# A change to a kernel

A Trainium2 kernel in Tile for eight cores. Each change is traced through the code before it is run; then its result is given, and at the end why.

## The inputs

From the reference program:

~~~python
kernel_name = 'mk_decoder_postln_d1_seqx_r8_a3f4e9'
~~~

The reference program's inputs, by name, type and shape, before any split over the cores:

~~~text
x: bfloat16 [4, 256, 256]
ctx_2048: bfloat16 [4, 256, 256]
L0_attn_Wq1: bfloat16 [256, 128]
L0_attn_Wq2: bfloat16 [128, 512]
L0_attn_Wk1: bfloat16 [256, 128]
L0_attn_Wk2: bfloat16 [128, 512]
L0_attn_Wv: bfloat16 [256, 512]
L0_attn_Wo: bfloat16 [512, 256]
L0_attn_norm_w: bfloat16 [512]
L0_ffn_w_gate: bfloat16 [1024, 256]
L0_ffn_w_up: bfloat16 [1024, 256]
L0_ffn_w_down: bfloat16 [256, 1024]
~~~

## The kernel

This version passes the check below.

~~~python
from concourse import bass, mybir
BF = mybir.dt.bfloat16
F32 = mybir.dt.float32
ACT = mybir.ActivationFunctionType
ALU = mybir.AluOpType
AX = mybir.AxisListType
def input_shard_spec():
    return {
        "x": (("core_a", "core_b"), None, None),
        "ctx_2048": (("core_a", "core_b"), "hbm", None),
    }
def kernel(tc, ins, outs):
    nc = tc.nc
    x, ctx = ins["x"], ins["ctx_2048"]
    out = outs[0]
    pid = nc.partition_id()
    half = pid % 2
    with (
        tc.sbuf_pool(name="const", bufs=1) as cp,
        tc.sbuf_pool(name="w", bufs=1) as wp,
        tc.sbuf_pool(name="act", bufs=1) as ap,
        tc.psum_pool(name="pt", bufs=2) as pt,
        tc.psum_pool(name="pm", bufs=6) as pm,
    ):
        def psT(name):
            return pt.tile([128, 1024], BF, name=name, tag="t")
        def psM(name):
            return pm.tile([128, 512], F32, name=name, tag="m")
        xs = wp.tile([128, 2, 256], BF, name="xs")
        xo = wp.tile([128, 256], BF, name="xo")
        cx = wp.tile([128, 256], BF, name="cx")
        wk1 = wp.tile([128, 2, 128], BF, name="wk1")
        wk2 = wp.tile([128, 512], BF, name="wk2")
        wq1 = wp.tile([128, 2, 128], BF, name="wq1")
        wq2 = wp.tile([128, 512], BF, name="wq2")
        wv = wp.tile([128, 2, 512], BF, name="wv")
        wo = wp.tile([128, 4, 256], BF, name="wo")
        nw = wp.tile([128, 4], BF, name="nw")
        wg = wp.tile([128, 8, 256], BF, name="wg")
        wu = wp.tile([128, 8, 256], BF, name="wu")
        wd = wp.tile([128, 2, 1024], BF, name="wd")
        nc.sync.dma_start(out=xs[:], in_=x[0].rearrange("(t p) d -> p t d", p=128))
        nc.scalar.dma_start(out=wk1[:], in_=ins["L0_attn_Wk1"].rearrange("(p c) h -> p c h", c=2))
        nc.sync.dma_start(out=wk2[:], in_=ins["L0_attn_Wk2"][:, :])
        nc.scalar.dma_start(out=wv[:], in_=ins["L0_attn_Wv"].rearrange("(p c) h -> p c h", c=2))
        nc.sync.dma_start(out=wq1[:], in_=ins["L0_attn_Wq1"].rearrange("(p c) h -> p c h", c=2))
        nc.sync.dma_start(out=wq2[:], in_=ins["L0_attn_Wq2"][:, :])
        nc.sync.dma_start(out=xo[:], in_=x[0, bass.ds(half * 128, 128), :])
        nc.scalar.dma_start(out=wo[:], in_=ins["L0_attn_Wo"].rearrange("(t p) d -> p t d", p=128))
        with nc.allow_non_contiguous_dma(reason="tiny"):
            nc.scalar.dma_start(out=nw[:], in_=ins["L0_attn_norm_w"].rearrange("(t p) -> p t", p=128))
        nc.sync.dma_start(out=cx[:], in_=ctx[0])
        nc.sync.dma_start(out=wg[:], in_=ins["L0_ffn_w_gate"].rearrange("(j p) d -> p j d", p=128))
        nc.scalar.dma_start(out=wu[:], in_=ins["L0_ffn_w_up"].rearrange("(j p) d -> p j d", p=128))
        nc.sync.dma_start(out=wd[:], in_=ins["L0_ffn_w_down"].rearrange("(c p) h -> p c h", p=128))
        ident = cp.tile([128, 128], BF, name="ident")
        nc.gpsimd.memset(ident[:], 1.0)
        nc.gpsimd.affine_select(
            out=ident[:], in_=ident[:], pattern=[[-1, 128]], compare_op=ALU.is_equal,
            fill=0.0, base=0, channel_multiplier=1,
        )
        q25 = cp.tile([128, 1], F32, name="q25")
        nc.vector.memset(q25[:], 0.25)
        ones1 = cp.tile([128, 1], BF, name="ones1")
        nc.vector.memset(ones1[:], 1.0)
        ones32 = cp.tile([128, 32], BF, name="ones32")
        nc.vector.memset(ones32[:], 1.0)
        mxp = cp.tile([128, 2, 4, 32], BF, name="mxp")
        nc.vector.memset(mxp[:], 0.0)
        sel = cp.tile([128, 128], BF, name="sel")
        nc.vector.memset(sel[:], 0.0)
        for h in range(4):
            nc.vector.memset(sel[32 * h : 32 * h + 1, :], 1.0)
        ptx = psT("ptx")
        xT = ap.tile([128, 2, 256], BF, name="xT")
        ptv = ptx[:].rearrange("p (c r) -> p c r", c=4)
        xsv = xs[:].rearrange("p t (d c) -> p t c d", c=2)
        for c in range(2):
            for t in range(2):
                nc.tensor.transpose(ptv[:, c, t * 128 : t * 128 + 128], xsv[:, t, c, :], ident[:])
            nc.vector.tensor_copy(xT[:, c, :], ptv[:, c, :])
        pu = psM("pu")
        for c in range(2):
            nc.tensor.matmul(pu[:, 0:256], wk1[:, c, :], xT[:, c, :], start=c == 0, stop=c == 1)
        uk = ap.tile([128, 256], BF, name="uk")
        nc.vector.tensor_copy(uk[:], pu[:, 0:256])
        t2 = ap.tile([128, 4, 256], F32, name="t2")
        t1 = ap.tile([128, 4, 256], F32, name="t1")
        aa = ap.tile([128, 4, 256], F32, name="aa")
        bb = ap.tile([128, 4, 256], F32, name="bb")
        hh = ap.tile([128, 4, 256], BF, name="hh")
        praw, pv = [], []
        for g in range(2):
            pr = psM("pr")
            for j in range(2):
                nc.tensor.matmul(pr[:, j * 256 : j * 256 + 256], wk2[:, (2 * g + j) * 128 : (2 * g + j + 1) * 128], uk[:], start=True, stop=True)
            nc.scalar.activation(t1[:, 2 * g : 2 * g + 2, :].rearrange("p a b -> p (a b)"), pr[:], ACT.Tanh, scale=0.5)
            nc.scalar.activation(t2[:, 2 * g : 2 * g + 2, :].rearrange("p a b -> p (a b)"), t1[:, 2 * g : 2 * g + 2, :].rearrange("p a b -> p (a b)"), ACT.Tanh, bias=q25[:], scale=0.25)
            pvt = psM("pvt")
            for j in range(2):
                for c in range(2):
                    nc.tensor.matmul(pvt[:, j * 256 : j * 256 + 256], wv[:, c, (2 * g + j) * 128 : (2 * g + j + 1) * 128], xT[:, c, :], start=c == 0, stop=c == 1)
            pv.append(pvt)
        puq = psM("puq")
        xoT = ap.tile([128, 2, 128], BF, name="xoT")
        ptq = psT("ptq")
        xov = xo[:].rearrange("p (d c) -> p c d", c=2)
        for c in range(2):
            nc.tensor.transpose(ptq[:, c * 128 : c * 128 + 128], xov[:, c, :], ident[:])
        nc.vector.tensor_copy(xoT[:].rearrange("p a b -> p (a b)"), ptq[:, 0:256])
        for c in range(2):
            nc.tensor.matmul(puq[:, 0:128], wq1[:, c, :], xoT[:, c, :], start=c == 0, stop=c == 1)
        uq = ap.tile([128, 128], BF, name="uq")
        nc.vector.tensor_copy(uq[:], puq[:, 0:128])
        pq = psM("pq")
        for j in range(4):
            nc.tensor.matmul(pq[:, j * 128 : j * 128 + 128], wq2[:, j * 128 : j * 128 + 128], uq[:], start=True, stop=True)
        tq = ap.tile([128, 512], F32, name="tq")
        nc.scalar.activation(tq[:], pq[:], ACT.Tanh, scale=0.5)
        q2 = ap.tile([128, 4, 128], BF, name="q2")
        nc.vector.scalar_tensor_tensor(q2[:].rearrange("p a b -> p (a b)"), tq[:], 1.0, pq[:], op0=ALU.add, op1=ALU.mult)
        for g in range(2):
            s = slice(2 * g, 2 * g + 2)
            f = lambda t: t[:, s, :].rearrange("p a b -> p (a b)")
            nc.vector.scalar_tensor_tensor(f(bb), f(t2), -1.0, pv[g][:], op0=ALU.add, op1=ALU.mult)
            nc.vector.tensor_scalar(f(aa), f(t2), 0.5, 0.5, op0=ALU.mult, op1=ALU.add)
            for j in (2 * g, 2 * g + 1):
                nc.vector.tensor_tensor_scan(hh[:, j, :], aa[:, j, :], bb[:, j, :], 0.0, op0=ALU.mult, op1=ALU.add)
        oT = ap.tile([128, 4, 128], BF, name="oT")
        sq = ap.tile([128, 4, 128], BF, name="sq")
        nc.vector.tensor_mul(oT[:], q2[:], hh[:, :, bass.ds(half * 128, 128)])
        nc.scalar.activation(sq[:], oT[:], ACT.Square)
        nwf = ap.tile([128, 4], F32, name="nwf")
        nc.vector.tensor_scalar_mul(nwf[:], nw[:], -1.0)
        wos = ap.tile([128, 4, 256], BF, name="wos")
        for j in range(4):
            nc.vector.tensor_scalar_mul(wos[:, j, :], wo[:, j, :], nwf[:, j : j + 1])
        py = psM("py")
        ps = psM("ps")
        for j in range(4):
            nc.tensor.matmul(py[:, 0:256], oT[:, j, :], wos[:, j, :], start=j == 0, stop=j == 3)
        for j in range(4):
            nc.tensor.matmul(ps[:, 0:1], sq[:, j, :], ones1[:], start=j == 0, stop=j == 3)
        I32 = mybir.dt.int32
        def rsqrt_of(name, src, scale, eps):
            V = ap.tile([128, 1], F32, name=name + "V")
            y = ap.tile([128, 1], F32, name=name + "y")
            t = ap.tile([128, 1], F32, name=name + "t")
            if scale is None:
                nc.vector.tensor_scalar(V[:], src, eps, 0.5, op0=ALU.add, op1=ALU.mult)
            else:
                nc.vector.tensor_scalar(V[:], src, 0.5 * scale, 0.5 * eps, op0=ALU.mult, op1=ALU.add)
            nc.vector.tensor_scalar(y[:].bitcast(I32), V[:].bitcast(I32), -0.5, float(0x5F3759DF - (1 << 22)), op0=ALU.mult, op1=ALU.add)
            for _ in range(2):
                nc.vector.tensor_scalar(t[:], y[:], y[:], V[:], op0=ALU.mult, op1=ALU.mult)
                nc.vector.tensor_scalar(y[:], t[:], -1.5, y[:], op0=ALU.add, op1=ALU.mult)
            return y
        def layernorm(name, src, dst):
            st = ap.tile([128, 6], F32, name=name + "st")
            mv = ap.tile([128, 2], F32, name=name + "mv")
            nc.vector.bn_stats(st[:], src)
            nc.vector.bn_aggr(mv[:], st[:])
            r = rsqrt_of(name + "r", mv[:, 1:2], None, 1e-5)
            nc.vector.tensor_scalar(dst, src, mv[:, 0:1], r[:], op0=ALU.subtract, op1=ALU.mult)
        rs = rsqrt_of("rs", ps[:, 0:1], 1.0 / 512, 16e-6)
        x1p = ap.tile([128, 256], F32, name="x1p")
        nc.vector.scalar_tensor_tensor(x1p[:], py[:, 0:256], rs[:], xo[:], op0=ALU.mult, op1=ALU.add)
        x1 = ap.tile([128, 256], BF, name="x1")
        layernorm("l1", x1p[:], x1[:])
        ptc = psT("ptc")
        cT = ap.tile([128, 2, 128], BF, name="cT")
        for c in range(2):
            nc.tensor.transpose(ptc[:, c * 128 : c * 128 + 128], cx[:, c * 128 : c * 128 + 128], ident[:])
        nc.vector.tensor_copy(cT[:].rearrange("p a b -> p (a b)"), ptc[:, 0:256])
        for h in range(4):
            r = slice(32 * h, 32 * h + 32)
            pqk = psM("pqk")
            for mc in range(2):
                nc.tensor.matmul(pqk[:, mc * 256 : mc * 256 + 256], x1[r, mc * 128 : mc * 128 + 128], cx[r, :], start=True, stop=True)
            nc.vector.tensor_reduce(mxp[:, :, h, 0], pqk[:].rearrange("p (a b) -> p a b", a=2), axis=AX.X, op=ALU.max, negate=True)
        ptm = psT("ptm")
        for mc in range(2):
            nc.tensor.transpose(ptm[:, mc * 128 : mc * 128 + 128], mxp[:, mc].rearrange("p a b -> p (a b)"), ident[:])
        nmT = ap.tile([128, 256], BF, name="nmT")
        nc.vector.tensor_copy(nmT[:], ptm[:, 0:256])
        sc = 1.0 / float(32 ** 0.5)
        Es = []
        for h in range(4):
            r = slice(32 * h, 32 * h + 32)
            pkt = psM("pkt")
            for n in range(2):
                nc.tensor.matmul(pkt[:, n * 256 : n * 256 + 256], cx[r, n * 128 : n * 128 + 128], x1[r, :], start=True, stop=False)
                nc.tensor.matmul(pkt[:, n * 256 : n * 256 + 256], sel[r, :], nmT[r, :], start=False, stop=True)
            E = ap.tile([128, 512], BF, name="E%d" % h)
            nc.scalar.activation(E[:], pkt[:], ACT.Exp, scale=sc)
            Es.append(E)
        pnd = psM("pnd")
        pdn = psM("pdn")
        for h in range(4):
            r = slice(32 * h, 32 * h + 32)
            for n in range(2):
                nc.tensor.matmul(pnd[r, 0:256], cT[:, n, r], Es[h][:, n * 256 : n * 256 + 256], start=n == 0, stop=n == 1, tile_position=(0, 32 * h))
            for n in range(2):
                nc.tensor.matmul(pdn[r, 0:256], ones32[:], Es[h][:, n * 256 : n * 256 + 256], start=n == 0, stop=n == 1, tile_position=(0, 32 * h))
        rd = ap.tile([128, 256], F32, name="rd")
        nc.vector.reciprocal(rd[:], pdn[:, 0:256])
        x2p = ap.tile([128, 256], F32, name="x2p")
        nc.vector.tensor_mul(x2p[:], pnd[:, 0:256], rd[:])
        nc.vector.tensor_add(x2p[:], x2p[:], x1[:])
        x2 = ap.tile([128, 256], BF, name="x2")
        layernorm("l2", x2p[:], x2[:])
        wgT = ap.tile([128, 2, 8, 128], BF, name="wgT")
        wuT = ap.tile([128, 2, 8, 128], BF, name="wuT")
        wdT = ap.tile([128, 8, 256], BF, name="wdT")
        k = 0
        for c in range(2):
            for src, dst in ((wg, wgT), (wu, wuT)):
                p = psT("pw")
                for j in range(8):
                    nc.tensor.transpose(p[:, j * 128 : j * 128 + 128], src[:, j, c * 128 : c * 128 + 128], ident[:])
                nc.scalar.copy(dst[:, c].rearrange("p a b -> p (a b)"), p[:])
        for g in range(2):
            p = psT("pw")
            pv4 = p[:].rearrange("p (j d) -> p j d", j=4)
            for j in range(4):
                for c in range(2):
                    jj = 4 * g + j
                    nc.tensor.transpose(pv4[:, j, c * 128 : c * 128 + 128], wd[:, c, jj * 128 : jj * 128 + 128], ident[:])
            nc.scalar.copy(wdT[:, 4 * g : 4 * g + 4, :], pv4)
        ptx2 = psT("ptx2")
        x2T = ap.tile([128, 2, 128], BF, name="x2T")
        for c in range(2):
            nc.tensor.transpose(ptx2[:, c * 128 : c * 128 + 128], x2[:, c * 128 : c * 128 + 128], ident[:])
        nc.vector.tensor_copy(x2T[:].rearrange("p a b -> p (a b)"), ptx2[:, 0:256])
        gd = ap.tile([128, 8, 128], BF, name="gd")
        py2 = psM("py2")
        for g in range(2):
            pg, pu2 = psM("pg"), psM("pu2")
            for j in range(4):
                for c in range(2):
                    nc.tensor.matmul(pg[:, j * 128 : j * 128 + 128], wgT[:, c, 4 * g + j, :], x2T[:, c, :], start=c == 0, stop=c == 1)
            for j in range(4):
                for c in range(2):
                    nc.tensor.matmul(pu2[:, j * 128 : j * 128 + 128], wuT[:, c, 4 * g + j, :], x2T[:, c, :], start=c == 0, stop=c == 1)
            tg = ap.tile([128, 512], F32, name="tg%d" % g)
            nc.scalar.activation(tg[:], pg[:], ACT.Tanh, scale=0.5)
            sg = ap.tile([128, 512], F32, name="sg%d" % g)
            nc.vector.scalar_tensor_tensor(sg[:], tg[:], 1.0, pg[:], op0=ALU.add, op1=ALU.mult)
            nc.vector.tensor_mul(gd[:, 4 * g : 4 * g + 4, :].rearrange("p a b -> p (a b)"), sg[:], pu2[:])
        for j in range(8):
            nc.tensor.matmul(py2[:, 0:256], gd[:, j, :], wdT[:, j, :], start=j == 0, stop=j == 7)
        x3p = ap.tile([128, 256], F32, name="x3p")
        nc.vector.scalar_tensor_tensor(x3p[:], py2[:, 0:256], 0.5, x2[:], op0=ALU.mult, op1=ALU.add)
        mine = ap.tile([128, 256], BF, name="mine")
        layernorm("l3", x3p[:], mine[:])
        every = ap.tile([128, 8, 256], BF, name="every")
        with tc.collective(replica_groups=[list(range(8))], shared_outs=[every[:]], sems=1) as cc:
            (recv,) = cc.sems
            inc = cc.remote_dma_broadcast_einops(every[:], mine[:], remote_sem=recv, repeat="R p f -> S p R f")
            cc.wait_inc(recv, inc, acquire=[every[:]])
        nc.sync.dma_start(out=out.rearrange("b n d -> (b n) d").rearrange("(r p) d -> p r d", p=128), in_=every[:])
~~~

## The check

Each version is built for the chip and then run in the instruction-level simulator with its race detector on. The run must end, and the outputs must be finite and agree with the reference within bounds. A version can fail by a data race, a semaphore race, a deadlock, NaN or inf, wrong values, a read of memory that it has not written, or a refusal by the build. The simulator fills memory that was never written with NaN and refuses most reads of bytes that still belong to an earlier tile. Tile gives a tile its slot at its first write; tiles of one tag take their slots in the order in which the code first writes them, while other ready work may be reordered; a deadlock over slots is found when the kernel is built.

## Change 1, to the kernel above

~~~diff
--- before.py
+++ after.py
@@ -13,21 +13,23 @@
     nc = tc.nc
     x, ctx = ins["x"], ins["ctx_2048"]
     out = outs[0]
+    nc.scalar.preload_act_table_set("sigmoid_and_others")
     pid = nc.partition_id()
     half = pid % 2
     with (
-        tc.sbuf_pool(name="const", bufs=1) as cp,
         tc.sbuf_pool(name="w", bufs=1) as wp,
         tc.sbuf_pool(name="act", bufs=1) as ap,
         tc.psum_pool(name="pt", bufs=2) as pt,
-        tc.psum_pool(name="pm", bufs=6) as pm,
+        tc.psum_pool(name="ph", bufs=8) as ph,
+        tc.psum_pool(name="pb", bufs=2) as pb,
     ):
         def psT(name):
             return pt.tile([128, 1024], BF, name=name, tag="t")
-        def psM(name):
-            return pm.tile([128, 512], F32, name=name, tag="m")
+        def psH(name):
+            return ph.tile([128, 256], F32, name=name, tag="h")
+        def psB(name):
+            return pb.tile([128, 512], F32, name=name, tag="b")
         xs = wp.tile([128, 2, 256], BF, name="xs")
-        xo = wp.tile([128, 256], BF, name="xo")
         cx = wp.tile([128, 256], BF, name="cx")
         wk1 = wp.tile([128, 2, 128], BF, name="wk1")
         wk2 = wp.tile([128, 512], BF, name="wk2")
@@ -40,141 +42,152 @@
         wu = wp.tile([128, 8, 256], BF, name="wu")
         wd = wp.tile([128, 2, 1024], BF, name="wd")
         nc.sync.dma_start(out=xs[:], in_=x[0].rearrange("(t p) d -> p t d", p=128))
-        nc.scalar.dma_start(out=wk1[:], in_=ins["L0_attn_Wk1"].rearrange("(p c) h -> p c h", c=2))
+        nc.sync.dma_start(out=wk1[:], in_=ins["L0_attn_Wk1"].rearrange("(p c) h -> p c h", c=2))
         nc.sync.dma_start(out=wk2[:], in_=ins["L0_attn_Wk2"][:, :])
-        nc.scalar.dma_start(out=wv[:], in_=ins["L0_attn_Wv"].rearrange("(p c) h -> p c h", c=2))
         nc.sync.dma_start(out=wq1[:], in_=ins["L0_attn_Wq1"].rearrange("(p c) h -> p c h", c=2))
+        nc.sync.dma_start(out=wv[:], in_=ins["L0_attn_Wv"].rearrange("(p c) h -> p c h", c=2))
         nc.sync.dma_start(out=wq2[:], in_=ins["L0_attn_Wq2"][:, :])
-        nc.sync.dma_start(out=xo[:], in_=x[0, bass.ds(half * 128, 128), :])
-        nc.scalar.dma_start(out=wo[:], in_=ins["L0_attn_Wo"].rearrange("(t p) d -> p t d", p=128))
-        with nc.allow_non_contiguous_dma(reason="tiny"):
-            nc.scalar.dma_start(out=nw[:], in_=ins["L0_attn_norm_w"].rearrange("(t p) -> p t", p=128))
+        nc.sync.dma_start(out=wo[:], in_=ins["L0_attn_Wo"].rearrange("(t p) d -> p t d", p=128))
         nc.sync.dma_start(out=cx[:], in_=ctx[0])
-        nc.sync.dma_start(out=wg[:], in_=ins["L0_ffn_w_gate"].rearrange("(j p) d -> p j d", p=128))
-        nc.scalar.dma_start(out=wu[:], in_=ins["L0_ffn_w_up"].rearrange("(j p) d -> p j d", p=128))
-        nc.sync.dma_start(out=wd[:], in_=ins["L0_ffn_w_down"].rearrange("(c p) h -> p c h", p=128))
-        ident = cp.tile([128, 128], BF, name="ident")
+        ident = wp.tile([128, 128], BF, name="ident")
         nc.gpsimd.memset(ident[:], 1.0)
         nc.gpsimd.affine_select(
             out=ident[:], in_=ident[:], pattern=[[-1, 128]], compare_op=ALU.is_equal,
             fill=0.0, base=0, channel_multiplier=1,
         )
-        q25 = cp.tile([128, 1], F32, name="q25")
-        nc.vector.memset(q25[:], 0.25)
-        ones1 = cp.tile([128, 1], BF, name="ones1")
+        xT = ap.tile([128, 2, 257], BF, name="xT")
+        nc.vector.memset(xT[:, :, 0:1], 0.0)
+        with nc.allow_non_contiguous_dma(reason="tiny"):
+            nc.gpsimd.dma_start(out=nw[:], in_=ins["L0_attn_norm_w"].rearrange("(t p) -> p t", p=128))
+        nc.gpsimd.dma_start(out=wg[:], in_=ins["L0_ffn_w_gate"].rearrange("(j p) d -> p j d", p=128))
+        nc.gpsimd.dma_start(out=wu[:], in_=ins["L0_ffn_w_up"].rearrange("(j p) d -> p j d", p=128))
+        nc.gpsimd.dma_start(out=wd[:], in_=ins["L0_ffn_w_down"].rearrange("(c p) h -> p c h", p=128))
+        ones1 = wp.tile([128, 1], BF, name="ones1")
         nc.vector.memset(ones1[:], 1.0)
-        ones32 = cp.tile([128, 32], BF, name="ones32")
-        nc.vector.memset(ones32[:], 1.0)
-        mxp = cp.tile([128, 2, 4, 32], BF, name="mxp")
+        onesv = wp.tile([128, 128], BF, name="onesv")
+        nc.vector.memset(onesv[:], 1.0 / 256)
+        mxp = wp.tile([128, 2, 4, 32], BF, name="mxp")
         nc.vector.memset(mxp[:], 0.0)
-        sel = cp.tile([128, 128], BF, name="sel")
+        sel = wp.tile([128, 128], BF, name="sel")
         nc.vector.memset(sel[:], 0.0)
         for h in range(4):
             nc.vector.memset(sel[32 * h : 32 * h + 1, :], 1.0)
-        ptx = psT("ptx")
-        xT = ap.tile([128, 2, 256], BF, name="xT")
-        ptv = ptx[:].rearrange("p (c r) -> p c r", c=4)
+        cTo = wp.tile([128, 2, 4, 33], BF, name="cTo")
+        nc.vector.memset(cTo[:, :, :, 32:33], 1.0)
+        CM = wp.tile([128, 2, 256], BF, name="CM")
+        nc.vector.memset(CM[:], -1.0 / 256)
         xsv = xs[:].rearrange("p t (d c) -> p t c d", c=2)
         for c in range(2):
+            ptx = psT("ptx")
             for t in range(2):
-                nc.tensor.transpose(ptv[:, c, t * 128 : t * 128 + 128], xsv[:, t, c, :], ident[:])
-            nc.vector.tensor_copy(xT[:, c, :], ptv[:, c, :])
-        pu = psM("pu")
-        for c in range(2):
-            nc.tensor.matmul(pu[:, 0:256], wk1[:, c, :], xT[:, c, :], start=c == 0, stop=c == 1)
+                nc.tensor.transpose(ptx[:, t * 128 : t * 128 + 128], xsv[:, t, c, :], ident[:])
+            if c == 0:
+                nc.vector.tensor_copy(xT[:, c, 1:257], ptx[:, 0:256])
+            else:
+                nc.scalar.copy(xT[:, c, 1:257], ptx[:, 0:256])
+        own = bass.ds(half * 128 + 1, 128)
+        puk, puq = psH("puk"), psH("puq")
+        for c in range(2):
+            nc.tensor.matmul(puk[:], wk1[:, c, :], xT[:, c, 1:257], start=c == 0, stop=c == 1)
         uk = ap.tile([128, 256], BF, name="uk")
-        nc.vector.tensor_copy(uk[:], pu[:, 0:256])
-        t2 = ap.tile([128, 4, 256], F32, name="t2")
-        t1 = ap.tile([128, 4, 256], F32, name="t1")
+        nc.vector.tensor_copy(uk[:], puk[:])
+        for c in range(2):
+            nc.tensor.matmul(puq[:, 0:128], wq1[:, c, :], xT[:, c, own], start=c == 0, stop=c == 1)
+        uq = ap.tile([128, 128], BF, name="uq")
+        nc.scalar.copy(uq[:], puq[:, 0:128])
+        xd = ap.tile([128, 2, 256], BF, name="xd")
+        nc.gpsimd.tensor_sub(xd[:], xT[:, :, 0:256], xT[:, :, 1:257])
+        s1 = ap.tile([128, 4, 256], F32, name="s1")
         aa = ap.tile([128, 4, 256], F32, name="aa")
-        bb = ap.tile([128, 4, 256], F32, name="bb")
         hh = ap.tile([128, 4, 256], BF, name="hh")
-        praw, pv = [], []
-        for g in range(2):
-            pr = psM("pr")
-            for j in range(2):
-                nc.tensor.matmul(pr[:, j * 256 : j * 256 + 256], wk2[:, (2 * g + j) * 128 : (2 * g + j + 1) * 128], uk[:], start=True, stop=True)
-            nc.scalar.activation(t1[:, 2 * g : 2 * g + 2, :].rearrange("p a b -> p (a b)"), pr[:], ACT.Tanh, scale=0.5)
-            nc.scalar.activation(t2[:, 2 * g : 2 * g + 2, :].rearrange("p a b -> p (a b)"), t1[:, 2 * g : 2 * g + 2, :].rearrange("p a b -> p (a b)"), ACT.Tanh, bias=q25[:], scale=0.25)
-            pvt = psM("pvt")
-            for j in range(2):
-                for c in range(2):
-                    nc.tensor.matmul(pvt[:, j * 256 : j * 256 + 256], wv[:, c, (2 * g + j) * 128 : (2 * g + j + 1) * 128], xT[:, c, :], start=c == 0, stop=c == 1)
-            pv.append(pvt)
-        puq = psM("puq")
-        xoT = ap.tile([128, 2, 128], BF, name="xoT")
-        ptq = psT("ptq")
-        xov = xo[:].rearrange("p (d c) -> p c d", c=2)
-        for c in range(2):
-            nc.tensor.transpose(ptq[:, c * 128 : c * 128 + 128], xov[:, c, :], ident[:])
-        nc.vector.tensor_copy(xoT[:].rearrange("p a b -> p (a b)"), ptq[:, 0:256])
-        for c in range(2):
-            nc.tensor.matmul(puq[:, 0:128], wq1[:, c, :], xoT[:, c, :], start=c == 0, stop=c == 1)
-        uq = ap.tile([128, 128], BF, name="uq")
-        nc.vector.tensor_copy(uq[:], puq[:, 0:128])
-        pq = psM("pq")
+        def gate1(j):
+            pr = psH("pr")
+            nc.tensor.matmul(pr[:], wk2[:, j * 128 : j * 128 + 128], uk[:], start=True, stop=True)
+            nc.scalar.activation(s1[:, j, :], pr[:], ACT.Sigmoid)
+        def gate2(j):
+            nc.scalar.activation(aa[:, j, :], s1[:, j, :], ACT.Sigmoid)
+        gate1(0)
+        gate2(0)
+        gate1(1)
+        gate2(1)
+        pv = psB("pv")
+        for j in range(4):
+            for c in range(2):
+                nc.tensor.matmul(pv[:, j * 128 : j * 128 + 128], wv[:, c, j * 128 : j * 128 + 128], xT[:, c, own], start=c == 0, stop=c == 1)
+        vo = ap.tile([128, 4, 128], BF, name="vo")
+        nc.vector.tensor_copy(vo[:].rearrange("p a b -> p (a b)"), pv[:])
+        pdv = []
+        def dv(j):
+            p = psH("pdv")
+            for c in range(2):
+                nc.tensor.matmul(p[:], wv[:, c, j * 128 : j * 128 + 128], xd[:, c, :], start=c == 0, stop=c == 1)
+            pdv.append(p)
+        def scan(j):
+            nc.vector.tensor_tensor_scan(hh[:, j, :], pdv[j][:], aa[:, j, :], 0.0, op0=ALU.add, op1=ALU.mult)
+        dv(0)
+        dv(1)
+        pq = psB("pq")
         for j in range(4):
             nc.tensor.matmul(pq[:, j * 128 : j * 128 + 128], wq2[:, j * 128 : j * 128 + 128], uq[:], start=True, stop=True)
-        tq = ap.tile([128, 512], F32, name="tq")
-        nc.scalar.activation(tq[:], pq[:], ACT.Tanh, scale=0.5)
+        scan(0)
+        sgq = ap.tile([128, 4, 128], BF, name="sgq")
+        nc.scalar.activation(sgq[:].rearrange("p a b -> p (a b)"), pq[:], ACT.Sigmoid)
+        gate1(2)
+        gate2(2)
+        gate1(3)
+        gate2(3)
+        nc.scalar.preload_act_table_set("natural_log_exp_and_others")
+        dv(2)
+        dv(3)
+        scan(1)
         q2 = ap.tile([128, 4, 128], BF, name="q2")
-        nc.vector.scalar_tensor_tensor(q2[:].rearrange("p a b -> p (a b)"), tq[:], 1.0, pq[:], op0=ALU.add, op1=ALU.mult)
-        for g in range(2):
-            s = slice(2 * g, 2 * g + 2)
-            f = lambda t: t[:, s, :].rearrange("p a b -> p (a b)")
-            nc.vector.scalar_tensor_tensor(f(bb), f(t2), -1.0, pv[g][:], op0=ALU.add, op1=ALU.mult)
-            nc.vector.tensor_scalar(f(aa), f(t2), 0.5, 0.5, op0=ALU.mult, op1=ALU.add)
-            for j in (2 * g, 2 * g + 1):
-                nc.vector.tensor_tensor_scan(hh[:, j, :], aa[:, j, :], bb[:, j, :], 0.0, op0=ALU.mult, op1=ALU.add)
+        nc.vector.tensor_mul(q2[:].rearrange("p a b -> p (a b)"), sgq[:].rearrange("p a b -> p (a b)"), pq[:])
+        scan(2)
+        scan(3)
+        nwf = ap.tile([128, 4], F32, name="nwf")
+        nc.gpsimd.tensor_copy(nwf[:], nw[:])
+        wos = ap.tile([128, 4, 256], BF, name="wos")
+        for j in range(4):
+            nc.gpsimd.tensor_scalar_mul(wos[:, j, :], wo[:, j, :], nwf[:, j : j + 1])
+        hv = ap.tile([128, 4, 128], BF, name="hv")
         oT = ap.tile([128, 4, 128], BF, name="oT")
         sq = ap.tile([128, 4, 128], BF, name="sq")
-        nc.vector.tensor_mul(oT[:], q2[:], hh[:, :, bass.ds(half * 128, 128)])
-        nc.scalar.activation(sq[:], oT[:], ACT.Square)
-        nwf = ap.tile([128, 4], F32, name="nwf")
-        nc.vector.tensor_scalar_mul(nwf[:], nw[:], -1.0)
-        wos = ap.tile([128, 4, 256], BF, name="wos")
-        for j in range(4):
-            nc.vector.tensor_scalar_mul(wos[:, j, :], wo[:, j, :], nwf[:, j : j + 1])
-        py = psM("py")
-        ps = psM("ps")
-        for j in range(4):
-            nc.tensor.matmul(py[:, 0:256], oT[:, j, :], wos[:, j, :], start=j == 0, stop=j == 3)
+        py, ps = psH("py"), psH("ps")
+        for j in range(4):
+            e = nc.vector if j == 3 else nc.gpsimd
+            e.tensor_add(hv[:, j, :], hh[:, j, bass.ds(half * 128, 128)], vo[:, j, :])
+            e.tensor_mul(oT[:, j, :], q2[:, j, :], hv[:, j, :])
+            nc.scalar.activation(sq[:, j, :], oT[:, j, :], ACT.Square)
         for j in range(4):
             nc.tensor.matmul(ps[:, 0:1], sq[:, j, :], ones1[:], start=j == 0, stop=j == 3)
-        I32 = mybir.dt.int32
-        def rsqrt_of(name, src, scale, eps):
-            V = ap.tile([128, 1], F32, name=name + "V")
-            y = ap.tile([128, 1], F32, name=name + "y")
-            t = ap.tile([128, 1], F32, name=name + "t")
-            if scale is None:
-                nc.vector.tensor_scalar(V[:], src, eps, 0.5, op0=ALU.add, op1=ALU.mult)
-            else:
-                nc.vector.tensor_scalar(V[:], src, 0.5 * scale, 0.5 * eps, op0=ALU.mult, op1=ALU.add)
-            nc.vector.tensor_scalar(y[:].bitcast(I32), V[:].bitcast(I32), -0.5, float(0x5F3759DF - (1 << 22)), op0=ALU.mult, op1=ALU.add)
-            for _ in range(2):
-                nc.vector.tensor_scalar(t[:], y[:], y[:], V[:], op0=ALU.mult, op1=ALU.mult)
-                nc.vector.tensor_scalar(y[:], t[:], -1.5, y[:], op0=ALU.add, op1=ALU.mult)
-            return y
-        def layernorm(name, src, dst):
-            st = ap.tile([128, 6], F32, name=name + "st")
-            mv = ap.tile([128, 2], F32, name=name + "mv")
-            nc.vector.bn_stats(st[:], src)
-            nc.vector.bn_aggr(mv[:], st[:])
-            r = rsqrt_of(name + "r", mv[:, 1:2], None, 1e-5)
-            nc.vector.tensor_scalar(dst, src, mv[:, 0:1], r[:], op0=ALU.subtract, op1=ALU.mult)
-        rs = rsqrt_of("rs", ps[:, 0:1], 1.0 / 512, 16e-6)
+        for j in range(4):
+            nc.tensor.matmul(py[:], oT[:, j, :], wos[:, j, :], start=j == 0, stop=j == 3)
+        def rstd(name, src, scale, eps, shape):
+            l = ap.tile(shape, F32, name=name + "l")
+            r = ap.tile(shape, F32, name=name + "r")
+            nc.scalar.activation(l[:], src, ACT.Ln, bias=eps, scale=scale)
+            nc.scalar.activation(r[:], l[:], ACT.Exp, scale=-0.5)
+            return r
+        rs = rstd("rs", ps[:, 0:1], 1.0 / 512, 1e-6, [128, 1])
         x1p = ap.tile([128, 256], F32, name="x1p")
-        nc.vector.scalar_tensor_tensor(x1p[:], py[:, 0:256], rs[:], xo[:], op0=ALU.mult, op1=ALU.add)
+        xo = xs[:, bass.ds(half, 1), :].rearrange("p a b -> p (a b)")
+        nc.vector.scalar_tensor_tensor(x1p[:], py[:], rs[:], xo, op0=ALU.mult, op1=ALU.add)
         x1 = ap.tile([128, 256], BF, name="x1")
-        layernorm("l1", x1p[:], x1[:])
+        st = ap.tile([128, 6], F32, name="st")
+        mv = ap.tile([128, 2], F32, name="mv")
+        nc.vector.bn_stats(st[:], x1p[:])
+        nc.vector.bn_aggr(mv[:], st[:])
+        r1 = rstd("r1", mv[:, 1:2], 1.0, 1e-5, [128, 1])
+        nc.vector.tensor_scalar(x1[:], x1p[:], mv[:, 0:1], r1[:], op0=ALU.subtract, op1=ALU.mult)
+        for c in range(2):
+            nc.gpsimd.tensor_tensor(CM[:, c, c * 128 : c * 128 + 128], CM[:, c, c * 128 : c * 128 + 128], ident[:], op=ALU.add)
         ptc = psT("ptc")
-        cT = ap.tile([128, 2, 128], BF, name="cT")
         for c in range(2):
             nc.tensor.transpose(ptc[:, c * 128 : c * 128 + 128], cx[:, c * 128 : c * 128 + 128], ident[:])
-        nc.vector.tensor_copy(cT[:].rearrange("p a b -> p (a b)"), ptc[:, 0:256])
+        nc.vector.tensor_copy(cTo[:, :, :, 0:32], ptc[:, 0:256].rearrange("p (n h c) -> p n h c", n=2, h=4))
         for h in range(4):
             r = slice(32 * h, 32 * h + 32)
-            pqk = psM("pqk")
+            pqk = psB("pqk")
             for mc in range(2):
                 nc.tensor.matmul(pqk[:, mc * 256 : mc * 256 + 256], x1[r, mc * 128 : mc * 128 + 128], cx[r, :], start=True, stop=True)
             nc.vector.tensor_reduce(mxp[:, :, h, 0], pqk[:].rearrange("p (a b) -> p a b", a=2), axis=AX.X, op=ALU.max, negate=True)
@@ -183,76 +196,93 @@
             nc.tensor.transpose(ptm[:, mc * 128 : mc * 128 + 128], mxp[:, mc].rearrange("p a b -> p (a b)"), ident[:])
         nmT = ap.tile([128, 256], BF, name="nmT")
         nc.vector.tensor_copy(nmT[:], ptm[:, 0:256])
+        ptx1 = psT("ptx1")
+        x1T = ap.tile([128, 2, 128], BF, name="x1T")
+        for c in range(2):
+            nc.tensor.transpose(ptx1[:, c * 128 : c * 128 + 128], x1[:, c * 128 : c * 128 + 128], ident[:])
+        nc.vector.tensor_copy(x1T[:].rearrange("p a b -> p (a b)"), ptx1[:, 0:256])
         sc = 1.0 / float(32 ** 0.5)
-        Es = []
+        po = [psH("po0"), psH("po1")]
+        pov = [p[:, 0:132].rearrange("p (h c) -> p h c", h=4) for p in po]
         for h in range(4):
             r = slice(32 * h, 32 * h + 32)
-            pkt = psM("pkt")
+            pkt = psB("pkt")
             for n in range(2):
                 nc.tensor.matmul(pkt[:, n * 256 : n * 256 + 256], cx[r, n * 128 : n * 128 + 128], x1[r, :], start=True, stop=False)
                 nc.tensor.matmul(pkt[:, n * 256 : n * 256 + 256], sel[r, :], nmT[r, :], start=False, stop=True)
-            E = ap.tile([128, 512], BF, name="E%d" % h)
-            nc.scalar.activation(E[:], pkt[:], ACT.Exp, scale=sc)
-            Es.append(E)
-        pnd = psM("pnd")
-        pdn = psM("pdn")
-        for h in range(4):
-            r = slice(32 * h, 32 * h + 32)
-            for n in range(2):
-                nc.tensor.matmul(pnd[r, 0:256], cT[:, n, r], Es[h][:, n * 256 : n * 256 + 256], start=n == 0, stop=n == 1, tile_position=(0, 32 * h))
-            for n in range(2):
-                nc.tensor.matmul(pdn[r, 0:256], ones32[:], Es[h][:, n * 256 : n * 256 + 256], start=n == 0, stop=n == 1, tile_position=(0, 32 * h))
-        rd = ap.tile([128, 256], F32, name="rd")
-        nc.vector.reciprocal(rd[:], pdn[:, 0:256])
-        x2p = ap.tile([128, 256], F32, name="x2p")
-        nc.vector.tensor_mul(x2p[:], pnd[:, 0:256], rd[:])
-        nc.vector.tensor_add(x2p[:], x2p[:], x1[:])
-        x2 = ap.tile([128, 256], BF, name="x2")
-        layernorm("l2", x2p[:], x2[:])
+            E = ap.tile([128, 2, 256], BF, name="E%d" % h)
+            nc.scalar.activation(E[:].rearrange("p a b -> p (a b)"), pkt[:], ACT.Exp, scale=sc)
+            for mc in range(2):
+                for n in range(2):
+                    nc.tensor.matmul(pov[mc][:, h, :], E[:, n, mc * 128 : mc * 128 + 128], cTo[:, n, h, :], start=n == 0, stop=n == 1)
+        aT = ap.tile([128, 2, 128], BF, name="aT")
+        px2 = psH("px2")
+        px2v = px2[:].rearrange("p (c r) -> p c r", c=2)
+        for mc in range(2):
+            rd = ap.tile([128, 4], F32, name="rd%d" % mc)
+            nc.vector.reciprocal(rd[:], pov[mc][:, :, 32])
+            nc.vector.tensor_tensor(
+                aT[:, mc, :].rearrange("p (h c) -> p h c", h=4), pov[mc][:, :, 0:32],
+                rd[:].rearrange("p (h o) -> p h o", o=1).to_broadcast([128, 4, 32]), op=ALU.mult)
+        for c in range(2):
+            for k in range(2):
+                nc.tensor.matmul(px2v[:, c, :], CM[:, k, c * 128 : c * 128 + 128], x1T[:, k, :], start=k == 0, stop=False)
+            for k in range(2):
+                nc.tensor.matmul(px2v[:, c, :], CM[:, k, c * 128 : c * 128 + 128], aT[:, k, :], start=False, stop=k == 1)
+        sqT = ap.tile([128, 2, 128], BF, name="sqT")
+        nc.scalar.activation(sqT[:].rearrange("p a b -> p (a b)"), px2[:], ACT.Square)
+        pS = psH("pS")
+        for c in range(2):
+            nc.tensor.matmul(pS[:, 0:128], onesv[:], sqT[:, c, :], start=c == 0, stop=c == 1)
+        r2 = rstd("r2", pS[:, 0:128], 1.0, 1e-5, [128, 128])
+        nc.scalar.preload_act_table_set("silu_and_others")
+        x2T = ap.tile([128, 2, 128], BF, name="x2T")
+        for c in range(2):
+            nc.vector.tensor_mul(x2T[:, c, :], px2v[:, c, :], r2[:])
         wgT = ap.tile([128, 2, 8, 128], BF, name="wgT")
         wuT = ap.tile([128, 2, 8, 128], BF, name="wuT")
         wdT = ap.tile([128, 8, 256], BF, name="wdT")
         k = 0
-        for c in range(2):
-            for src, dst in ((wg, wgT), (wu, wuT)):
-                p = psT("pw")
-                for j in range(8):
-                    nc.tensor.transpose(p[:, j * 128 : j * 128 + 128], src[:, j, c * 128 : c * 128 + 128], ident[:])
-                nc.scalar.copy(dst[:, c].rearrange("p a b -> p (a b)"), p[:])
-        for g in range(2):
-            p = psT("pw")
-            pv4 = p[:].rearrange("p (j d) -> p j d", j=4)
-            for j in range(4):
+        for src, dst in ((wg, wgT), (wu, wuT)):
+            for g in range(2):
                 for c in range(2):
-                    jj = 4 * g + j
-                    nc.tensor.transpose(pv4[:, j, c * 128 : c * 128 + 128], wd[:, c, jj * 128 : jj * 128 + 128], ident[:])
-            nc.scalar.copy(wdT[:, 4 * g : 4 * g + 4, :], pv4)
-        ptx2 = psT("ptx2")
-        x2T = ap.tile([128, 2, 128], BF, name="x2T")
-        for c in range(2):
-            nc.tensor.transpose(ptx2[:, c * 128 : c * 128 + 128], x2[:, c * 128 : c * 128 + 128], ident[:])
-        nc.vector.tensor_copy(x2T[:].rearrange("p a b -> p (a b)"), ptx2[:, 0:256])
+                    p = psT("pw")
+                    for j in range(4):
+                        nc.tensor.transpose(p[:, j * 128 : j * 128 + 128], src[:, 4 * g + j, c * 128 : c * 128 + 128], ident[:])
+                    e = nc.scalar.copy if k % 2 else nc.vector.tensor_copy
+                    e(dst[:, c, 4 * g : 4 * g + 4, :].rearrange("p a b -> p (a b)"), p[:, 0:512])
+                    k += 1
+        for j in range(8):
+            p = psH("pwd")
+            for c in range(2):
+                nc.tensor.matmul(p[:], wd[:, c, j * 128 : j * 128 + 128], CM[:, c, :], start=c == 0, stop=c == 1)
+            e = nc.scalar.copy if k % 2 else nc.vector.tensor_copy
+            e(wdT[:, j, :], p[:])
+            k += 1
         gd = ap.tile([128, 8, 128], BF, name="gd")
-        py2 = psM("py2")
-        for g in range(2):
-            pg, pu2 = psM("pg"), psM("pu2")
-            for j in range(4):
+        py2 = psB("py2")
+        for c in range(2):
+            nc.tensor.matmul(py2[:, 0:256], x2T[:, c, :], CM[:, c, :], start=c == 0, stop=False)
+        for g in range(4):
+            pg, pu2 = psH("pg"), psH("pu2")
+            for j in range(2):
                 for c in range(2):
-                    nc.tensor.matmul(pg[:, j * 128 : j * 128 + 128], wgT[:, c, 4 * g + j, :], x2T[:, c, :], start=c == 0, stop=c == 1)
-            for j in range(4):
+                    nc.tensor.matmul(pg[:, j * 128 : j * 128 + 128], wgT[:, c, 2 * g + j, :], x2T[:, c, :], start=c == 0, stop=c == 1)
+            for j in range(2):
                 for c in range(2):
-                    nc.tensor.matmul(pu2[:, j * 128 : j * 128 + 128], wuT[:, c, 4 * g + j, :], x2T[:, c, :], start=c == 0, stop=c == 1)
-            tg = ap.tile([128, 512], F32, name="tg%d" % g)
-            nc.scalar.activation(tg[:], pg[:], ACT.Tanh, scale=0.5)
-            sg = ap.tile([128, 512], F32, name="sg%d" % g)
-            nc.vector.scalar_tensor_tensor(sg[:], tg[:], 1.0, pg[:], op0=ALU.add, op1=ALU.mult)
-            nc.vector.tensor_mul(gd[:, 4 * g : 4 * g + 4, :].rearrange("p a b -> p (a b)"), sg[:], pu2[:])
+                    nc.tensor.matmul(pu2[:, j * 128 : j * 128 + 128], wuT[:, c, 2 * g + j, :], x2T[:, c, :], start=c == 0, stop=c == 1)
+            sg = ap.tile([128, 256], BF, name="sg%d" % g)
+            nc.scalar.activation(sg[:], pg[:], ACT.Silu)
+            nc.vector.tensor_mul(gd[:, 2 * g : 2 * g + 2, :].rearrange("p a b -> p (a b)"), sg[:], pu2[:])
+        nc.scalar.preload_act_table_set("natural_log_exp_and_others")
         for j in range(8):
-            nc.tensor.matmul(py2[:, 0:256], gd[:, j, :], wdT[:, j, :], start=j == 0, stop=j == 7)
-        x3p = ap.tile([128, 256], F32, name="x3p")
-        nc.vector.scalar_tensor_tensor(x3p[:], py2[:, 0:256], 0.5, x2[:], op0=ALU.mult, op1=ALU.add)
+            nc.tensor.matmul(py2[:, 0:256], gd[:, j, :], wdT[:, j, :], start=False, stop=j == 7)
+        junk = ap.tile([128, 256], BF, name="junk")
+        ss3 = ap.tile([128, 1], F32, name="ss3")
+        nc.scalar.activation(junk[:], py2[:, 0:256], ACT.Square, accum_out=ss3[:])
+        r3 = rstd("r3", ss3[:], 1.0 / 256, 1e-5, [128, 1])
         mine = ap.tile([128, 256], BF, name="mine")
-        layernorm("l3", x3p[:], mine[:])
+        nc.vector.tensor_scalar_mul(mine[:], py2[:, 0:256], r3[:])
         every = ap.tile([128, 8, 256], BF, name="every")
         with tc.collective(replica_groups=[list(range(8))], shared_outs=[every[:]], sems=1) as cc:
             (recv,) = cc.sems
~~~

### Trace

1. The hunks, in order.
 - Pools: `cp` goes. `pm` (6 slots, tag "m") becomes `ph` (8 slots of [128,256] F32, tag "h") and `pb` (2 slots of [128,512] F32, tag "b"). `pt` stays at 2. Table preloads are added.
 - Loads: queues change, and `xo` is no longer loaded. Constants move to `wp`; `onesv`, `cTo` and `CM` are new.
 - `xT` becomes [128,2,257] with a zero column, and `xd` holds differences.
 - Gates use Sigmoid, and the scan becomes add-then-mult on `pdv`. `hv`, `oT` and `sq` are made per j.
 - `rstd` uses Ln/Exp with a float bias.
 - Attention accumulates in `po0`/`po1` at 33 columns per head. `px2` is centred through `CM`.
 - FFN: weights are transposed in half tiles, `wdT` comes from `wd` times `CM`, `py2` starts with the residual, Silu replaces Tanh.

2. PSUM space, in bytes per partition.
 - Before: `pt` is 2 × 1024 × 2 = 4096 and `pm` is 6 × 512 × 4 = 12288. The sum is 16384, exactly 8 banks.
 - After, by raw size: `pt` 4096, `ph` 8 × 256 × 4 = 8192, `pb` 2 × 2048 = 4096. The sum is again 16384, with no slack.
 - The raw sum works only if two "h" tiles share a 2 KiB bank. The pool rule, however, pads a PSUM tile to one bank, and two live tiles never share a bank. Each "h" slot then takes 2048 bytes: 2 + 8 + 2 = 12 banks, or 24576 bytes.
 - The Trainium skill's PSUM page gives 8 banks of 2 KiB per partition, 16 KiB in all. The demand exceeds that by 8192 bytes.

3. Could lifetimes reduce this? All three pools open in one `with (` header and close together at the end of the kernel. Each has a single tag ("t", "h", "b"), so each reserves its full `bufs`. No pool's banks come free for another, and the excess stands under the padding rule.

4. Is the scan still the same recurrence? Before, `t2` = tanh(0.25·tanh(r/2)+0.25) and `aa` = 0.5·t2+0.5, which equals sigmoid(sigmoid(r)); `gate1` and `gate2` compute that. Before, `bb` = (t2−1)·v = −2(1−a)v. Let g = h − v with h = a·h' + (1−a)v. Then g = a·(g' + v' − v). `xd` is `xT[:, :, 0:256]` minus `xT[:, :, 1:257]`, so `pdv` is v' − v, and `op0=ALU.add, op1=ALU.mult` gives (state + pdv)·aa. At t = 0 the memset column supplies v' = 0, so g = −a·v and h = (1−a)v. `hv` adds `vo` back.

5. The old factors were −2 in h and 2 in `q2`, so `oT` was −4 times the true value. That explained eps 16e-6 and the negated `nwf`. Now all are 1, with eps 1e-6 and no negation. These agree.

6. Does own-half indexing hold? `own` is `bass.ds(half * 128 + 1, 128)`, which skips the zero column. `xs[:, bass.ds(half, 1), :]` is token half·128 + p, the old `xo` row.

7. Attention layout. The old `pnd[r, 0:256]` had head rows by x1 columns. The new `pov[mc][:, h, :]` has x1 columns mc·128+p by 32 rows plus the ones column. `cTo[:, n, h, 0:32]` is `ptc` column n·128 + 32h + c. Column 32 was memset to 1.0, so `pov[mc][:, :, 32]` is the denominator. For h = 0, 1 and 3 the columns are 0–32, 33–65 and 99–131, below 256. Each two-matmul group closes before the next `start`, so clearing a bank's bits does not break an open sum.

8. Centring. `CM` is −1/256 with `ident` added on block c; 255/256 is exact in bf16. `px2` is the centred (x1 + attention) transposed, and `onesv` averages the squares over 256 features. `py2` takes `x2T` times `CM` with `start=c == 0`, then `gd` times the centred `wdT` with `start=False`. Its mean is zero, so `scale=1.0 / 256` on the sum of squares is the variance. It lies in a "b" tile, away from the "h" starts.

9. Tag order, if 8 "h" slots existed. First writes run puk, puq, pr0, pr1, pdv0, pdv1, pr2, pr3, pdv2, pdv3, ps, py. pdv2 needs puk's slot, read by then into `uk`; pdv3 needs puq's, read into `uq`. `po0` and `po1` stay live only until `aT`, with `px2` after them. Tag "b" moves through pv, pq, four pqk, four pkt, py2, each read before the slot is needed again. No cycle appears.

10. Engine legality. Every gpsimd compute operand is in SBUF. `scan` and the `q2` multiply take one PSUM input each, and so does the `aT` multiply. PSUM writes come from TensorE only. `bias=eps` with 1e-6 or 1e-5 is a float where the former code passed the tile `q25[:]`. The skill says bias may be an immediate; whether this builder accepts these values is not printed, so it remains a second, smaller build risk.

11. Unwritten reads: `xT` column 0 is memset, `mxp` is zeroed, `nmT` and `x1T` are copied whole, and `xd` covers 256 columns. `ps[:, 0:1]` and `pS[:, 0:128]` read only written columns. None is open.

12. Weighing: the arithmetic closes throughout. The finding that comes first, at pool allocation and on every schedule, is twelve bank-padded PSUM slots against eight banks. The doubt is that the raw bytes fit exactly, so a packing allocator would accept them. The forecast is that the build refuses the kernel for lack of PSUM space.

Verdict before the run: the build refuses it (chance of passing: 30 in 100).

### Result

The version was refused by the build.

~~~text
ValueError: Not enough space for pool "ph" with 16 kb per partition, max_allocated=0 in MemoryType.PSUM. There was 6 banks left
Pool allocated at kernel.py:28
~~~

## Trying a fix

Step 2 found this fault: `ph` asks for 16 kb per partition, eight bank-padded slots, with 6 banks left after `pt`. As `pb` needs two of those, the repair must cut `ph` to four; shrinking either neighbour could not free enough.

~~~diff
--- before.py
+++ after.py
@@ -21,5 +21,5 @@
         tc.sbuf_pool(name="act", bufs=1) as ap,
         tc.psum_pool(name="pt", bufs=2) as pt,
-        tc.psum_pool(name="ph", bufs=8) as ph,
+        tc.psum_pool(name="ph", bufs=4) as ph,
         tc.psum_pool(name="pb", bufs=2) as pb,
     ):
~~~

The pools now take 2 + 4 + 2 = 8 banks. In code order at most three "h" tiles are live at once: `pdv` 1, 2 and 3 before `scan(1)`, or `po0`, `po1` and an early `px2`. Each release rests only on work whose inputs are already made, so four slots should not deadlock. The remaining risk is behind the first fault: `bias=eps` as a float, and the table preloads, have not yet been built. Chance of passing: 69 in 100.

The patched version passed the check.

The run confirms that 2 + 4 + 2 banks fit, that four "h" slots do not deadlock, and that the float `bias=eps` and the table preloads build; the patched version was not run on a chip. The patch cures the fault for the check. It gives up four of the change's eight "h" slots. That the repair "must cut `ph` to four" holds only while `pt` and `pb` keep two slots each: the eight banks could also be split as `pt` 1, `ph` 5, `pb` 2, which is untested.

## Why change 1 failed

The deciding rule is Tile's: a PSUM tile of at most 2 KiB per partition is padded to one bank, however small its raw size. The bank count and size come from the Trainium skill's PSUM page. Before the change nothing depended on the padding: every slot of `pt` and `pm` was already exactly one full bank, so raw bytes and banks gave the same sum.

On a chip. The build refuses this version, so no program exists and nothing reaches a chip.

The trace in hindsight. The forecast was right, and step 2 decided it; step 3 rightly gave the pools no shared banks. Step 12's doubt about "a packing allocator" is settled by the message. Step 9's order of first writes matches the code for both tags, though its "h" list stops at `px2`, and `pS`, `pwd`, `pg` and `pu2` follow. It assumed eight slots; the patched version shows that four give no deadlock either. Step 10's doubt about `bias=eps` is settled too: the patched version keeps those calls, and it builds and passes.

To carry over. When a change splits a PSUM pool into more slots of smaller tiles, count each slot of at most 2 KiB per partition as one whole bank, and add the `bufs`, once for each tag, of all PSUM pools open together against 8 banks, not the raw bytes.
